# A change to a kernel

A Trainium2 kernel in raw Bass. Each change is traced through the code before it is run; then its result is given, and at the end why.

## The inputs

From the reference program:

~~~python
kernel_name = 'mk_gps_d1_gnn_r8_ea4e23'
~~~

The reference program's inputs, by name, type and shape:

~~~text
x: float32 [12500, 256]
src: int32 [212500]
dst: int32 [212500]
edge_weight: float32 [212500]
L0_gnn_weight: float32 [256, 256]
L0_mix_Wqkv: float32 [768, 256]
L0_mix_ln1_g: float32 [256]
L0_mix_ln1_b: float32 [256]
L0_mix_W1: float32 [256, 256]
L0_mix_b1: float32 [256]
L0_mix_W2: float32 [256, 256]
L0_mix_b2: float32 [256]
L0_mix_ln2_g: float32 [256]
L0_mix_ln2_b: float32 [256]
L0_ffn_attention_mask: float32 [8, 1, 1, 512]
L0_ffn_wr: float32 [256, 1]
L0_ffn_br: float32 [1]
L0_ffn_w1: float32 [256, 1024]
L0_ffn_b1: float32 [1024]
L0_ffn_w2: float32 [1024, 256]
L0_ffn_b2: float32 [256]
~~~

## The kernel

This version passes the check below. Parts that the changes do not touch are left out, as marked.

~~~python
import concourse.bass as bass
from concourse import mybir
from contextlib import ExitStack
import numpy as np
N, C, E, HEADS, HID, NQKV = 12500, 256, 212500, 8, 1024, 768
P = 128
CC = C // P
NT = (N + P - 1) // P
LASTROWS = N - (NT - 1) * P
KEEP = max(1, int(0.5 * N)) - 1
FP = -(-KEEP // (2 * P))
EPS_LN, EPS_ATTN = 1e-5, 1e-6
T = 13
SBE = T * P
NSB = -(-E // SBE)
EPAD = NSB * SBE
ETAIL = E - (NSB - 1) * SBE
PC = 7
S = 2 * PC
NPR = PC * P
V = 6
# ... lines 22 to 36 left out
NG = NT // G
# ... lines 38 to 40 left out
def gps_layer_kernel(nc, x, src, dst, edge_weight, gnn_w, wqkv, ln1_g, ln1_b, w1, b1, w2, b2,
# ... lines 42 to 49 left out
    drel_d = nc.dram_tensor("slot_rows_in_window", [NSB, S * P], BF16).ap()
# ... lines 51 to 58 left out
    with ExitStack() as ctx:
# ... lines 60 to 76 left out
        before = sb("before", [P, P], BF16)
# ... lines 78 to 86 left out
        rowbuf = sb("rowbuf", [P, 2 * S, RW])
# ... lines 88 to 90 left out
        wl = sb("wl", [P, 2, S, 3])
        dslot = sb("dslot", [P, 2, S], I32)
        dsg = sb("dsg", [P, S], I32)
        posf = sb("posf", [P, PC])
        posu = sb("posu", [P, S], U32)
        drw = sb("drw", [S, 2, P], BF16)
        qtab = sb("qtab", [P, PC, 3], BF16)
# ... lines 98 to 129 left out
        metab = half(0, T * V * NSB, tabs).rearrange("p (s t v) -> p s t v", t=T, v=V)
# ... lines 131 to 135 left out
        drb = half(0, 2 * S * P, mb).rearrange("p (k e) -> p k e", k=2)
        oht = half(1792, S * P, mb)
        win = half(2688, 2 * 3 * C, mb).rearrange("p (k f) -> p k f", k=2)
        ohp = half(3456, T * P, mb).rearrange("p (t e) -> p t e", t=T)
        rhs = half(4288, T * S * V, mb).rearrange("p (t s v) -> p t s v", t=T, s=S)
        ohs = half(4834, T * S + 2, mb)[:, 0:T * S].rearrange("p (t s) -> p t s", t=T)
# ... lines 142 to 202 left out
        wts, idx, place, rstd = (part(2560 + k * NT, NT, of=mb) for k in range(4))
        mv = part(2560 + 4 * NT, NT, 2, of=mb)
        scr = part(2560 + 6 * NT, 4 * NT, of=mb)
        ohb = half(2560 + 10 * NT, 4 * NT, mb).rearrange("p (k n) -> p k n", k=4)
        newt_t = part(2560 + 12 * NT, 3, NT, of=mb)
        bits = part(2560 + 15 * NT, 16, 6, of=mb).bitcast(I32)
        hits = part(4200, 3, NT, of=mb)
        minus, twice, tile_b = part(4500, NT, of=mb), part(4600, NT, of=mb), half(4700, NT, mb)
        idl = mb[:, 4760:4760 + 2 * FP + 4].bitcast(U32)
        lid = part(4820, 2 * FP, of=mb)
        wsel, wmask = part(4880, 2, 2, of=mb), part(4884, 2, of=mb)
        LT = NT // G
        lots = half(0, 2 * LT * P, mb).rearrange("p (k t e) -> p k t e", k=2, t=LT)
        spots = half(10752, 2 * FP * NT, acc).rearrange("p (j t) -> p j t", t=NT)
        marks = half(5376, 4 * FP * NT, acc).rearrange("p (a j t) -> p a j t", a=2, t=NT)
        xid = posu[:, 0:4].rearrange("p (s u) -> p s u", s=2)
        x3 = [node[:, 0:GC], tabs[:, 2 * CC * HID:2 * CC * HID + GC]]
        prod = rowflat[:, 0:2 * GC].rearrange("p (s t c) -> p s t c", s=2, t=G)
        x3T, fo, base, fy = (part(4 * C * k, 2, 2 * C) for k in range(4))
        xc = [part(16 * C + s * 2 * RW, 2, RW) for s in range(2)]
# ... lines 223 to 230 stand in the diff
            "padset", "src_in", "dst_in", "ew_in", "wraw_in", "iotas", "consts", "dstep", "pstep"))
        (raw_ready, tab_mm, tab_read, viol_ready, viol_mm, flag_ready) = (sem(n) for n in (
            "raw_ready", "tab_mm", "tab_read", "viol_ready", "viol_mm", "flag_ready"))
        (browr_ready, brow_out, wmix_out, wmix_in, tabs_done) = (sem(n) for n in (
            "browr_ready", "brow_out", "wmix_out", "wmix_in", "tabs_done"))
        browb_in = [sem(f"browb_in{k}") for k in range(QD)]
        (ohT_ready, ht_mm, scan_done, pairs_ready, tri_mm, bias_ready, rts_ready, prod_made, slot_mm) = (
            sem(n) for n in ("ohT_ready", "ht_mm", "scan_done", "pairs_ready", "tri_mm", "bias_ready", "rts_ready",
                             "prod_made", "slot_mm"))
        (slotr_ready, slot_tr, slots_done, g_ready, cs_mm, d_ready, delta_mm, first_ready, first_mm) = (
            sem(n) for n in ("slotr_ready", "slot_tr", "slots_done", "g_ready", "cs_mm", "d_ready", "delta_mm",
                             "first_ready", "first_mm"))
        (meta_ready, gb_ready, gb_out, gb_in, del_ready) = (sem(n) for n in (
            "meta_ready", "gb_ready", "gb_out", "gb_in", "del_ready"))
        cleared, cleared_first, clear_ok = sem("cleared"), sem("cleared_first"), sem("clear_ok")
        xg_in = [sem(f"xg_in{s}") for s in range(2)]
        xg_out = [sem(f"xg_out{s}") for s in range(2)]
        xn_out = [sem(f"xn_out{s}") for s in range(2)]
        (xn_ready, tr_mm, xnT_ready, sup_mm, sup_ready, rest_ready, spl_done) = (sem(n) for n in (
            "xn_ready", "tr_mm", "xnT_ready", "sup_mm", "sup_ready", "rest_ready", "spl_done"))
        (ohs_ready, rhs_ready, perm_mm, w_ready, drel_ready, loc_ready, drelT_mm, drw_ready, g_made, pos_mm,
         pos_read, pos_ready, ohtA_ready, ohtB_ready, exp_mm, row_ready, meta_out, ds_out) = (sem(n) for n in (
             "ohs_ready", "rhs_ready", "perm_mm", "w_ready", "drel_ready", "loc_ready", "drelT_mm", "drw_ready",
             "g_made", "pos_mm", "pos_read", "pos_ready", "ohtA_ready", "ohtB_ready", "exp_mm", "row_ready",
             "meta_out", "ds_out"))
        win_in = [sem(f"win_in{k}") for k in range(2)]
        drw_out = [sem(f"drw_out{k}") for k in range(2)]
# ... lines 258 to 260 left out
        xnTb_in = [sem(f"xnTb_in{u}") for u in range(2)]
        (q_mm, kv_mm, elu_a, elu_v, kv_acc, kvb_ready) = (sem(n) for n in (
            "q_mm", "kv_mm", "elu_parts", "elu_done", "kv_acc", "kvb_ready"))
        q_out = [sem(f"q_out{k}") for k in range(2)]
        (qT_in, xnb_in, x_in, t_mm, x1_ready, x1T_mm, x1T_ready, h_mm, h_ready, y_mm, mix_done) = (sem(n) for n in (
            "qT_in", "xnb_in", "x_in", "t_mm", "x1_ready", "x1T_mm", "x1T_ready", "h_mm", "h_ready", "y_mm",
            "mix_done"))
        fw_in, w_in, w2_in, t_read, xnb_read, xb_ready, y_left = (sem(n) for n in (
            "fw_in", "w_in", "w2_in", "t_read", "xnb_read", "xb_ready", "y_left"))
        rows_left, norm_ready = sem("rows_left"), sem("norm_ready")
        passed, bits_ready = sem("passed"), sem("bits_ready")
        r_in = [sem(f"rows_in{k}") for k in range(KB)]
        (ohw_ready, grp_mm, acc_done, cnt_ready, cnt_mm) = (sem(n) for n in (
            "ohw_ready", "grp_mm", "acc_done", "cnt_ready", "cnt_mm"))
        (x3T_mm, x3T_ready, fh_mm, fh_ready, fy_mm, o_ready) = (sem(n) for n in (
            "x3T_mm", "x3T_ready", "fh_mm", "fh_ready", "fy_mm", "o_ready"))
        sums_ready = sem("sums_ready")
        (rows_ready, norm_set, xid_ready, idu_ready, fo_out, fo_free) = (sem(n) for n in (
            "rows_ready", "norm_set", "xid_ready", "idu_ready", "fo_out", "fo_free"))
        prod_ready, prod_read = sem("prod_ready"), sem("prod_read")
        x3_out = [sem(f"x3_out{s}") for s in range(2)]
# ... lines 282 to 288 stand in the diff
        XT0, FH0 = 1, 2
        TREAD0, FO0, PROD0 = 2, 2, 2 * G
        TAB = 6 + 16
        NA = NT // 2
        FRONT, BACK = 0, 2
        block = ctx.enter_context(nc.Block())
        tiles_of = lambda d: d.rearrange("(t p) c -> t p c", p=P)
        lanes = lambda d: d.rearrange("t p c -> p t c")
        def clear(eng, table, i, done):
            at = eng.value_load(table[0:1, ds(i, 1)], min_val=0, max_val=(NGROUPS - 1) * GS)
            eng.dma_start(rows_d[ds(at, GS), :].rearrange("(p k) f -> p (k f)", p=P), zrow[:, :]).then_inc(done, 16)
        def blocks_of_main(eng, step, chain=None, mixed=0, attention=True):
            if attention:
                with eng.Fori(0, NA // 2) as h:
                    for k in range(2):
                        step(h, k, att=2 * h + k)
            h0 = NA // 2
            step(h0, 0, att=2 * h0, last_att=True)
            step(h0, 1, mix=0, front=True)
            step(h0 + 1, 0, mix=1, front=True, mid=True)
            step(h0 + 1, 1, mix=2, front=True, mid=True, back=True)
            turns = (NA - 5) // 4
            with eng.Fori(0, turns) as g:
                if chain is not None:
# ... lines 313 to 321 left out
            if chain is not None:
# ... lines 323 to 333 left out
        def _(sp):
# ... lines 335 to 359 left out
            def x_load_last(s):
                sp.dma_start(x_g[s][:, 0:G - 1, :], lanes(xr[(NG - 1) * G:NT - 1])).then_inc(xg_in[s], 16)
# ... lines 362 to 381 left out
            def stage_out(s, g, i, more):
# ... lines 383 to 385 left out
                if more:
                    sp.wait_ge(xn_out[s], 16 * (i + 1))
                    sp.sem_inc(passed, 1)
                    more(s, g + 2)
# ... lines 390 to 393 left out
            def head_step(i, more, first=False):
                for s in range(2):
# ... lines 396 to 400 left out
                    stage_out(s, 2 * i + s, i, more)
# ... lines 402 to 405 left out
            with sp.Fori(1, NG // 2 - 2) as i:
                head_step(i, x_load)
            head_step(NG // 2 - 2, lambda s, g: x_load_last(s) if s else x_load(s, g))
            head_step(NG // 2 - 1, None)
            for j in range(2 * NG + 2, NQ):
                for k in range(QD):
                    browb_load(j, k)
            sup_out(1, NG - 1)
            for s in range(2):
                sp.wait_ge(xg_out[s], 32 * (1 + NG // 2))
                sp.wait_ge(xn_out[s], 16 * (NG // 2))
# ... lines 417 to 420 left out
            def rows_in_window(i, k, turn):
                sp.wait_ge(drw_ready, i + 1)
                sp.dma_start(drel_d[ds(i, 1), :].rearrange("a (s e) -> (a s) e", e=P), drw[:, k, :]).then_inc(
                    drw_out[k], 16)
                sp.wait_ge(drw_out[k], 16 * turn)
            def rows_read(i, k):
                sp.dma_start(drb[:, k, :], drel_d[ds(i, 1), :].to_broadcast([P, S * P])).then_inc(drb_in[k], 16)
# ... lines 428 to 439 left out
            def step(h, k, att=None, last_att=False, mix=None, front=False, mid=False, back=False):
                i = 2 * h + k
                static = isinstance(i, int)
                if not static or i + 1 < NSB:
                    sp.wait_ge(exp_mm, EXP0 + PC * i)
                    window(i + 1, 1 - k)
                more = mix is not None and front and not (isinstance(mix, int) and mix == NA - 1)
                if att is not None and not last_att:
                    sp.wait_ge(kv_mm, 2 * att + 1)
                    att_load(0, 2 * att + 2)
                if more:
                    sp.wait_ge(t_mm, mix + 1)
                    qT_load(mix + 1)
                if not static or i + 2 < NSB:
# ... lines 454 to 456 left out
                if att is not None:
                    for c in range(2 if not last_att else CLEARS - 1 - 4 * (NA // 2)):
                        clear(sp, pf_late, 2 * att + c + 1, cleared)
                    if not last_att:
                        sp.wait_ge(kv_mm, 2 * att + 2)
                        att_load(1, 2 * att + 3)
                    sp.wait_ge(elu_v, ELUV0 + 6 * att + 5)
                    sp.dma_start(lanes(qT_d[ds(2 * att, 2)]), qTb[k]).then_inc(q_out[k], 16)
# ... lines 465 to 473 left out
                if more:
                    sp.wait_ge(xnb_read, mix + 1)
                    xnb_load(mix + 1)
                if mid:
                    sp.wait_ge(mix_done, MIX0 + 2 * (mix - 1))
# ... lines 479 to 498 left out
            sp.wait_ge(exp_mm, EXP0 + PC * NSB)
# ... lines 500 to 503 left out
            for k in range(2):
                sp.wait_ge(scat[k], 16 * PC * (NSB // 2))
# ... lines 506 to 528 left out
            with sp.Fori(0, NG // 2 - 1) as i:
                for s in range(2):
                    tail_store(2 * i + s, s)
            tail_store(NG - 2, 0)
            tail_store(NG - 1, 1, last=True)
        @block.gpsimd
        def _(pool):
# ... lines 536 to 539 left out
            pool.sem_inc(rows_left, LEFT0)
# ... lines 541 to 554 left out
            with pool.Fori(0, NG // 2) as i:
# ... lines 556 to 566 left out
            chain.leave(NG // 2)
# ... lines 568 to 579 left out
            def step(h, k, att=None, last_att=False, mix=None, front=False, mid=False, back=False):
# ... lines 581 to 583 left out
                pool.wait_ge(meta_out, i + 1)
# ... lines 585 to 588 left out
                with pool.If(wide > 0):
                    g.tensor_tensor(dsg[:, :], dslot[:, k, :], firstb[:, ds(i, 1)].to_broadcast([P, S]),
                                    ALU.add).then_inc(dsg_ready, 1)
                    pool.wait_ge(dsg_ready, i + 1)
                    pool.wait_ge(row_ready, ROW0 + PC * (i + 1))
                    pool.sem_inc(passed, 1)
                    for s in range(S):
                        r = rowbuf[:, S * k + s, 0:C]
                        g.indirect_dma_start(g3[:, :], None, sup_d,
                                             bass.IndirectOffsetOnAxis(dsg[:, s:s + 1].bitcast(U32), 0)).then_inc(gath, 16)
                        pool.wait_ge(gath, 16 * (S * i + s + 1))
                        pool.sem_inc(passed, 1)
                        g.tensor_tensor(r, g3[:, 0:C], g3[:, C:2 * C], ALU.add).then_inc(gadd, 1)
                        pool.wait_ge(gadd, 2 * (S * i + s) + 1)
                        pool.sem_inc(passed, 1)
                        g.tensor_tensor(r, r, g3[:, 2 * C:3 * C], ALU.add).then_inc(gadd, 1)
                        pool.wait_ge(gadd, 2 * (S * i + s) + 2)
                        pool.sem_inc(passed, 1)
                for c in range(PC):
                    pool.wait_ge(row_ready, ROW0 + PC * i + c + 1)
                    pool.sem_inc(passed, 1)
                    g.indirect_dma_start(pairs_d, bass.IndirectOffsetOnAxis(posu[:, PC * k + c:PC * k + c + 1], 0),
                                         rowbuf[:, S * k + 2 * c:S * k + 2 * c + 2, :].rearrange("p a b -> p (a b)"),
                                         None).then_inc(scat[k], 16)
                    if c == 2 and not first:
                        pool.wait_ge(scat[1 - k], 16 * PC * (h + k))
# ... lines 615 to 629 left out
            pool.wait_ge(mix_done, MIX0 + 2 * NA)
# ... lines 631 to 663 left out
            for s in range(2):
                pool.wait_ge(x3_out[s], 16 * (NG // 2))
                pool.wait_ge(base_out[s], 16 * (NG // 2 + s))
# ... lines 667 to 681 left out
        def _(pe):
            mm, tp = nc.tensor.matmul, nc.tensor.transpose
            pe.sem_inc(exp_mm, EXP0)
# ... lines 685 to 711 left out
            mm(ps[0:1, TRI, POS:POS + 1], tk[:, 0:1], onesf[:, 0:1], start=True, stop=True).then_inc(viol_mm, 1)
            pe.wait_ge(first_ready, 1)
            mm(ps[:, TRI, 0:NSB], onesf[:, :], pball[:, :], start=True, stop=True).then_inc(first_mm, 1)
            def slot_bounds(start, stop):
                for b in range(4):
                    for u in range(2):
                        last = mm(ps[:, SLOT + b, 208 * u:208 * u + 208], zeros_b[:, 0:P], zeros_b[:, :],
                                  start=start and u == 0, stop=stop and u == 1)
                return last
            def kv_bounds(start, stop):
                for u in range(2):
                    last = mm(ps[:, KVA, u * (P + 1):(u + 1) * (P + 1)], zeros_b[:, 0:P], zeros_b[:, 0:P + 1],
# ... lines 724 to 726 left out
            def heads(j, par):
                pe.wait_ge(ohT_ready, QD * (j + 1))
                pe.wait_ge(scan_done, j)
                for t in range(T):
                    last = mm(ps[:, HT, :], ident_h, ohT[:, QD * par:QD * (par + 1), t * P:(t + 1) * P],
                              start=t == 0, stop=t == T - 1)
                last.then_inc(ht_mm, 1)
            def bases(j):
                pe.wait_ge(pairs_ready, j + 1)
                pe.wait_ge(bias_ready, j)
                mm(ps[:, TRI, 0:QD], tri, small[:, 2, :], start=True, stop=True).then_inc(tri_mm, 1)
            def slots(j, k):
                pe.wait_ge(prod_made, 2 * QD + QD * j + k + 1)
                pe.sem_inc(passed, 1)
                for b in range(4):
                    last = mm(ps[:, SLOT + b, 0:416], onecol[:, ds(P - 1 - (QD * j + k), P)],
# ... lines 743 to 751 left out
            def support(i, s, t):
# ... lines 753 to 757 left out
                for c in range(CC):
                    last = mm(ps[:, SUPP, 0:C], xnT_g[s][:, t, c * P:(c + 1) * P], gw_s[:, c, :],
                              start=c == 0, stop=c == CC - 1)
                last.then_inc(sup_mm, 1)
            def quad(j, par, more=True, tile=lambda k: None):
                if more:
                    heads(j + 1, 1 - par)
                for k in range(QD):
                    slots(j, k)
                    if k == QD - 1 and more:
# ... lines 768 to 774 left out
            with pe.Fori(0, NG // 2) as i:
                for s in range(2):
                    xn_transpose(i, s, 0)
                    quad(4 * i + 2 * s, 0, tile=lambda k: support(i, s, k))
                    quad(4 * i + 2 * s + 1, 1, tile=lambda k: support(i, s, QD + k) if QD + k < G else None)
            for j in range(2 * NG, NQ):
                quad(j, j % 2, more=j + 1 < NQ)
            slot_bounds(False, True).then_inc(slot_mm, 1)
            pe.wait_ge(g_ready, 2)
            mm(ps[:, HT, 0:NT], tabl[:, 0, :], tabl[:, 1, 0:NT], start=True, stop=True)
            mm(ps[:, HT, P:P + 1], tri, gcol[:, :], start=True, stop=True).then_inc(cs_mm, 1)
            pe.wait_ge(g_ready, 3)
            mm(ps[0:1, HT, P + 1:P + 2], tabl[:, 13, 0:1], onesf[:, 0:1], start=True, stop=True).then_inc(cs_mm, 1)
            pe.wait_ge(slotr_ready, 4)
            for q in range(4):
                for r in range(min(4, T - 4 * q)):
                    last = tp(ps[:, SLOT + q, r * P:(r + 1) * P], slotr[:, (4 * q + r) * P:(4 * q + r + 1) * P], ident[:, :])
                last.then_inc(slot_tr, 1)
            pe.wait_ge(d_ready, 1)
            mm(ps[:, TRI, 0:NSB], tabl[:, 2, :], tabl[:, 3, :], start=True, stop=True).then_inc(delta_mm, 1)
            pe.wait_ge(slots_done, 4)
            pe.wait_ge(del_ready, 1)
            pe.wait_ge(sup_ready, SUP0 + NT)
            kv_bounds(True, False)
# ... lines 799 to 805 stand in the diff
                pe.wait_ge(drel_ready, i + 1)
                tp(ps[0:S, TP, 0:P], wl[:, k, :, 2], ident[:, :]).then_inc(drelT_mm, 1)
            def positions(i):
                pe.wait_ge(g_made, i + 1)
                pe.sem_inc(passed, 1)
                q = ps[:, TP, POS:POS + 3 * PC]
                mm(q, ident_b[:, :], qtab[:, :, :].rearrange("p c v -> p (c v)"), start=True, stop=False)
                for c in range(PC):
                    last = mm(ps[:, TP, POS + 3 * c:POS + 3 * c + 3], gq[:, c * P:(c + 1) * P],
                              delt[:, ds(i, 1), :].rearrange("p a v -> p (a v)"), start=False, stop=c == PC - 1)
                last.then_inc(pos_mm, 1)
            def expand(h, k, c):
                i = 2 * h + k
                if c == 0:
                    pe.wait_ge(ohtA_ready, i + 1)
# ... lines 821 to 831 stand in the diff
                pe.wait_ge(xnTb_in[u], 16 * (2 * h + k + 1))
                pe.wait_ge(elu_a, 5 * n + 7)
                for m in range(CC):
                    for c in range(CC):
                        last = mm(ps[:, QPS, u * C + m * P:u * C + (m + 1) * P], wqkvT[:, c, m * P:(m + 1) * P],
                                  xnT_b[u][:, c * P:(c + 1) * P], start=c == 0, stop=c == CC - 1)
                last.then_inc(q_mm, 1)
                for c in range(CC):
                    last = mm(ps[:, KVPS + u, :], xnT_b[u][:, c * P:(c + 1) * P], wqkvT[:, c, C:3 * C],
                              start=c == 0, stop=c == CC - 1)
                last.then_inc(kv_mm, 1)
            def kv_sum(n, u):
                pe.wait_ge(elu_v, ELUV0 + 3 * n + 3)
                pe.wait_ge(elu_a, ELUA0 + 5 * n + 5)
                for c in range(CC):
                    last = mm(ps[:, KVA, c * (P + 1):(c + 1) * (P + 1)], kk[:, u, c * P:(c + 1) * P],
                              vext[:, u, c, :], start=False, stop=False)
                last.then_inc(kv_acc, 1)
            def attend(m):
                pe.wait_ge(qT_in, 16 * (m + 1))
                pe.wait_ge(t_read, 2 * m + 2)
                for u in range(2):
                    for c in range(CC):
                        last = mm(ps[:, TPS + u, c * (P + 4):(c + 1) * (P + 4)], qTm[:, u, c * P:(c + 1) * P],
                                  kvb[:, c, :], start=True, stop=True)
                last.then_inc(t_mm, 1)
            def x1_transpose(m):
                pe.wait_ge(x1_ready, X10 + 2 * (m + 1))
                pe.wait_ge(h_ready, H0 + 2 * m)
# ... lines 861 to 864 left out
                last.then_inc(x1T_mm, 1)
            def mlp_up(m):
                pe.wait_ge(x1T_ready, m + 1)
                for o in range(CC):
                    for c in range(CC):
                        last = mm(ps[:, HPS, o * C:(o + 1) * C], w1T[:, c, o * P:(o + 1) * P], x1T[:, c, :],
                                  start=c == 0, stop=c == CC - 1)
                last.then_inc(h_mm, 1)
            def mlp_down(m):
                pe.wait_ge(h_ready, H0 + 2 * (m + 1))
                pe.wait_ge(y_left, m + 1)
                for u in range(2):
                    for o in range(CC):
                        mm(ps[:, YPS, u * C:(u + 1) * C], hT[:, o, u * P:(u + 1) * P], w2T[:, o, :],
                           start=o == 0, stop=False)
                    for c in range(CC):
                        mm(ps[:, YPS, u * C + c * P:u * C + (c + 1) * P], x1T[:, c, u * P:(u + 1) * P], diag_g1[:, c, :],
                           start=False, stop=False)
                    last = mm(ps[:, YPS, u * C:(u + 1) * C], onesf[0:1, :], vec[0:1, B2, :], start=False, stop=True)
                last.then_inc(y_mm, 1)
            def step(h, k, att=None, last_att=False, mix=None, front=False, mid=False, back=False):
                i = 2 * h + k
                static = isinstance(i, int)
                if not static or i + 2 < NSB:
                    pe.wait_ge(w_ready, i + 2)
                    pe.wait_ge(loc_ready, i + 2)
                    perm(i + 2)
                if front:
                    if static and mix == 0:
                        pe.wait_ge(kvb_ready, 1)
                        pe.wait_ge(wmix_in, 16)
                        pe.wait_ge(elu_a, ELUA0 + 5 * NT)
                    attend(mix)
                expand(h, k, 0)
                if mid:
                    x1_transpose(mix - 1)
                expand(h, k, 1)
                if att is not None:
                    qkv(h, k, 2 * att, 0)
                if not static or i + 2 < NSB:
                    pe.wait_ge(pos_read, i + 1)
                    rows_transpose(i + 2, k)
                expand(h, k, 2)
                if mid:
                    mlp_up(mix - 1)
                expand(h, k, 3)
                if att is not None:
                    qkv(h, k, 2 * att + 1, 1)
                if not static or i + 2 < NSB:
                    pe.wait_ge(drw_ready, i + 3)
                if not static or i + 1 < NSB:
                    pe.wait_ge(pos_read, i + 1)
                    positions(i + 1)
                expand(h, k, 4)
                if mid:
                    mlp_down(mix - 1)
                if att is not None:
                    kv_sum(2 * att, 0)
                expand(h, k, 5)
                expand(h, k, 6)
                if att is not None:
                    kv_sum(2 * att + 1, 1)
                if last_att:
                    kv_bounds(False, True).then_inc(kv_acc, 1)
            for i in range(2):
                if i:
                    pe.wait_ge(w_ready, i)
                    pe.wait_ge(loc_ready, i)
                perm(i)
                if i:
                    pe.wait_ge(drw_ready, i)
                rows_transpose(i, i)
            pe.wait_ge(drw_ready, 2)
            positions(0)
            blocks_of_main(pe, step)
            pe.wait_ge(mix_done, MIX0 + 2 * NA)
            pe.wait_ge(row_ready, ROW0 + PC * NSB)
            steps = pe.value_load(meta[0:1, 1:2], min_val=1, max_val=NGMAX // RG + 1)
            with pe.Fori(0, steps) as i:
                for k in range(KB):
                    pe.wait_ge(r_in[k], 16 * (i + 1))
                    pe.wait_ge(sums_ready, KB * i + k + 1)
                    for h in range(2):
                        grp = RG * i + 2 * k + h
                        for t in range(2):
                            pe.wait_ge(ohw_ready, 2 * grp + t + 1)
                            s = 2 * h + t
                            last = mm(ps[:, GRP + k, h * C:(h + 1) * C], ohw[:, k % 2, s * P:(s + 1) * P],
                                      rowbuf[:, BT * k + s, 0:C], start=t == 0, stop=t == 1)
                        last.then_inc(grp_mm, 1)
            with pe.Fori(0, 16) as i:
                pe.wait_ge(cnt_ready, i + 1)
                mm(ps[:, 0, 0:3], ones_b[:, :], cntb[:, :], start=True, stop=True).then_inc(cnt_mm, 1)
            pe.wait_ge(cnt_ready, 17)
            mm(ps[:, 0, 0:NT], ones_b[:, :], ohb[:, 0, 0:NT], start=True, stop=True)
            mm(ps[:, 1, 0:NT], ones_b[:, :], ohb[:, 1, 0:NT], start=True, stop=True)
            mm(ps[:, 2, 0:NT], before[:, :], ohb[:, 1, 0:NT], start=True, stop=True).then_inc(cnt_mm, 1)
            pe.wait_ge(cnt_ready, 18)
            mm(ps[:, 3, 0:NT], ones_b[:, :], ohb[:, 2, 0:NT], start=True, stop=True)
            mm(ps[:, 3, NT:2 * NT], before[:, :], ohb[:, 2, 0:NT], start=True, stop=True).then_inc(cnt_mm, 1)
            for q in range(G):
                pe.wait_ge(cnt_ready, 18 + 3 + q)
                for t in range(LT):
                    i = LT * q + t
                    last = mm(ps[:, 6, 0:4 * FP], lots[:, q % 2, t, :], marks.rearrange("p a j t -> p (a j) t")[:, :, i],
# ... lines 970 to 980 left out
            def ffn_up(i, s):
                pe.wait_ge(x3T_ready, XT0 + i + 1)
                for m in range(HID // P):
                    pe.wait_ge(fh_ready, 8 * i + m + 1)
                    for c in range(CC):
                        last = mm(ps[:, 2 + m % 2, 0:C], fw1_s[:, c, m * P:(m + 1) * P],
                                  x3T[:, s, c * 2 * P:(c + 1) * 2 * P], start=c == 0, stop=c == CC - 1)
                    last.then_inc(fh_mm, 1)
            def ffn_down(i, s, first=False):
# ... lines 990 to 992 left out
                for u in range(2):
                    for m in range(HID // P):
                        last = mm(ps[:, 4 + s, u * C:(u + 1) * C], fhT[:, s, m, u * P:(u + 1) * P], fw2_s[:, m, :],
# ... lines 996 to 1011 left out
        def _(act):
            A = nc.scalar.activation
            act.sem_inc(xnT_ready, XNT0)
            act.sem_inc(sup_ready, SUP0)
            act.sem_inc(row_ready, ROW0)
# ... lines 1017 to 1019 left out
            act.sem_inc(x1_ready, X10)
            act.sem_inc(h_ready, H0)
# ... lines 1022 to 1025 left out
            for job, o in enumerate(wq):
                act.wait_ge(tab_mm, job + 1)
                if job == 4:
                    act.wait_ge(wraw_in, 112)
                    for c in range(CC):
                        last = A(o[:, c * C:(c + 1) * C], ps[:, job % 8, c * C:(c + 1) * C], ACT.Copy,
# ... lines 1032 to 1034 left out
                A(o, ps[:, job % 8, 0:o.shape[1]], ACT.Copy).then_inc(tab_read, 1)
            t3 = lambda a: a.rearrange("p (t s) -> p t s", t=T)
            tables = ((bktA,), (meta6[:, :, 3, :],), (t3(wT), meta6[:, :, 0, :]), (t3(drelT), meta6[:, :, 4, :]))
            for k, outs in enumerate(tables):
                for q in range(4):
                    job, n = 6 + 4 * k + q, min(4, T - 4 * q)
                    act.wait_ge(tab_mm, job + 1)
                    for o in outs:
                        last = A(o[:, 4 * q:4 * q + n, :],
                                 ps[:, job % 8, 0:n * P].rearrange("p (t s) -> p t s", t=n), ACT.Copy)
                    last.then_inc(tab_read, 1)
            def normalise(i, s):
                act.wait_ge(norm_ready, 2 * i + s + 1)
                for t in range(G):
                    A(x_g[s][:, t, :], x_g[s][:, t, :], ACT.Identity, scale=rs[:, t:t + 1],
                      bias=nb[:, t:t + 1]).then_inc(xn_ready, 1)
            def xnT_tile(i, s, t):
# ... lines 1052 to 1054 left out
                A(xnT_g[s][:, t, :], ps[:, TPX, 0:C], ACT.Copy).then_inc(xnT_ready, 1)
            def support(i, s, t):
# ... lines 1057 to 1061 left out
                A(r1t[:, (s * G + t) % 2, :], ps[:, SUPP, 0:C], ACT.Copy)
                A(sup_g[s][:, t, 0:C], ps[:, SUPP, 0:C], ACT.Copy).then_inc(sup_ready, 1)
            def ranks(j, par):
                act.wait_ge(bias_ready, j + 1)
                act.wait_ge(prod_made, QD * (j + 1))
                for k in range(QD):
                    A(rts[:, par, k, :], buf[:, k * P:(k + 1) * P], ACT.Identity,
                      bias=small[:, 3, k:k + 1]).then_inc(rts_ready, 1)
            def group(i, s, more=True):
# ... lines 1071 to 1074 left out
                ranks(4 * i + 2 * s + 1, 1)
                support(i, s, QD)
                if more:
                    normalise(i + s, 1 - s)
                for t in range(QD + 1, G):
                    support(i, s, t)
            normalise(0, 0)
            with act.Fori(0, NG // 2 - 1) as i:
                for s in range(2):
                    group(i, s)
            for s in range(2):
                group(NG // 2 - 1, s, more=s == 0)
            for j in range(2 * NG, NQ):
                ranks(j, j % 2)
            act.wait_ge(slot_mm, SLOT0 + NSB + 1)
            for b in range(4):
                A(slotr[:, 416 * b:416 * (b + 1)], ps[:, SLOT + b, 0:416], ACT.Copy).then_inc(slotr_ready, 1)
            for s in range(2):
                act.wait_ge(xg_out[s], 32 * (1 + NG // 2))
            act.wait_ge(consts, 7)
# ... lines 1095 to 1101 stand in the diff
                A(drw[:, k, :], ps[0:S, TP, 0:P], ACT.Copy).then_inc(drw_ready, 1)
# ... lines 1103 to 1109 stand in the diff
                A(eq[:, u, :], ps[:, QPS, u * C:(u + 1) * C], ACT.Exp).then_inc(elu_a, 1)
                A(rq[:, u, :], ps[:, QPS, u * C:(u + 1) * C], ACT.Relu).then_inc(elu_a, 1)
                act.wait_ge(kv_mm, n + 1)
                A(ek[:, u, :], ps[:, KVPS + u, 0:C], ACT.Exp).then_inc(elu_a, 1)
                A(rk[:, u, :], ps[:, KVPS + u, 0:C], ACT.Relu).then_inc(elu_a, 1)
                act.wait_ge(kv_acc, n + 1)
                A(vext[:, u, :, 0:P], ps[:, KVPS + u, C:2 * C].rearrange("p (c f) -> p c f", c=CC), ACT.Copy,
                  scale=maskc[:, ds(n, 1)]).then_inc(elu_a, 1)
            def step(h, k, att=None, last_att=False, mix=None, front=False, mid=False, back=False):
                i = 2 * h + k
                more = not isinstance(i, int) or i + 2 < NSB
                act.wait_ge(rows_left, i + 1)
                act.wait_ge(loc_ready, i + 1)
                act.wait_ge(w_ready, i + 1)
                act.wait_ge(drel_ready, i + 1)
                A(rowbuf[:, S * k:S * (k + 1), C:RW], wl[:, k, :, 0:2], ACT.Copy).then_inc(meta_out, 1)
                A(dslot[:, k, :], wl[:, k, :, 2], ACT.Copy).then_inc(ds_out, 1)
                if more:
                    act.wait_ge(meta_out, i + 1)
                    place_of(i + 2, k)
                evict(i, k, 0)
                if mid:
                    act.wait_ge(x1T_mm, mix)
                    A(x1T.rearrange("p c r -> p (c r)"), ps[:, XTPS, :], ACT.Copy).then_inc(x1T_ready, 1)
                evict(i, k, 1)
                if att is not None:
                    elu_parts(2 * att, 0)
                if more:
                    act.wait_ge(drw_out[k], 16 * (h + 1))
                    rows_of(i + 2, k)
                evict(i, k, 2)
                if mid:
                    act.wait_ge(h_mm, mix)
                    for m in range(CC):
                        A(hT[:, m, :], ps[:, HPS, m * C:(m + 1) * C], ACT.Gelu,
                          bias=b1_c[:, m:m + 1]).then_inc(h_ready, 1)
                evict(i, k, 3)
                if att is not None:
                    elu_parts(2 * att + 1, 1)
                for c in range(4, PC):
                    evict(i, k, c)
                if front:
                    act.wait_ge(norm_ready, NORM0 + mix + 1)
                    for u in range(2):
                        A(x1[:, u, :], y2[:, u, :], ACT.Identity, scale=rs[:, FRONT + u:FRONT + u + 1],
                          bias=nb[:, FRONT + u:FRONT + u + 1]).then_inc(x1_ready, 1)
                if front and not mid:
                    A(spare[:, :], one[:, :], ACT.Gelu).then_inc(passed, 1)
            act.wait_ge(tabs_done, 1)
            for i in range(2):
                place_of(i, i)
                rows_of(i, i)
            act.wait_ge(w_in, 16 * 6)
            blocks_of_main(act, step)
            def served_copy(i, s):
                act.wait_ge(x3T_mm, i + 1)
                A(x3T[:, s, :], ps[:, 0, :], ACT.Copy).then_inc(x3T_ready, 1)
            def hidden(i, s):
                for m in range(HID // P):
                    act.wait_ge(fh_mm, 8 * i + m + 1)
                    A(fhT[:, s, m, :], ps[:, 2 + m % 2, 0:C], ACT.Gelu_apprx_tanh,
                      bias=fb1_c[:, m:m + 1]).then_inc(fh_ready, 1)
            act.wait_ge(mix_done, MIX0 + 2 * NA)
            steps = act.value_load(meta[0:1, 1:2], min_val=1, max_val=NGMAX // RG + 1)
            with act.Fori(0, steps) as i:
                for k in range(KB):
                    act.wait_ge(grp_mm, GRP0 + RG * i + 2 * k + 2)
                    act.wait_ge(acc_done, RG * i + 2 * k + 2)
                    A(sums[:, k, :], ps[:, GRP + k, :], ACT.Copy).then_inc(sums_ready, 1)
            with act.Fori(0, NG // 2) as i:
                for s in range(2):
                    act.wait_ge(prod_ready, 2 * i + s + 1)
                    for t in range(G):
                        A(prod[:, s, t, :], prod[:, s, t, :], ACT.Copy,
                          accum_out=wts[:, ds(2 * G * i + G * s + t, 1)]).then_inc(prod_read, 1)
            def tail_rows(n, s, first=False):
                if not first:
                    act.wait_ge(x3_out[s], 8 * (n - s))
                for t in range(G):
                    A(rowbuf[:, s * G + t, 0:C], acc[:, ds(n * GC + t * C, C)], ACT.Identity,
                      scale=rstd[:, ds(G * n + t, 1)], bias=minus[:, ds(G * n + t, 1)]).then_inc(rows_ready, 1)
                A(rowbuf[:, s * G:(s + 1) * G, C], wts[:, ds(G * n, G)], ACT.Copy).then_inc(rows_ready, 1)
                if not first:
                    act.wait_ge(base_out[s], 8 * (n - s))
                for t in range(G):
                    A(x3[s][:, t * C:(t + 1) * C], acc[:, ds(n * GC + t * C, C)], ACT.Identity,
# ... lines 1196 to 1199 left out
            with act.Fori(1, NG // 2) as i:
# ... lines 1201 to 1216 left out
        def _(dve):
# ... lines 1218 to 1245 left out
            v.sem_inc(mix_done, MIX0)
# ... lines 1247 to 1274 left out
            v_link(v.tensor_copy(qtab[:, :, 0], lane[:, 0:1].to_broadcast([P, PC])))
            v_link(v.tensor_scalar(qtab[:, :, 1], cols[:, 0:PC], float(P), None, ALU.mult))
# ... lines 1277 to 1361 left out
            with dve.Fori(0, NG // 2 - 1) as i:
# ... lines 1363 to 1367 left out
            chain.leave(NG // 2 - 1)
            for j in range(2 * NG - 4, NQ):
                if j == 2 * NG - 3:
                    group_norm(NG // 2 - 1, 1)
# ... lines 1372 to 1432 left out
            for k, m in enumerate((255, 0xFF00, -65536)):
                v_link(v.tensor_scalar(d2.bitcast(I32), dlt.bitcast(I32), m, None, ALU.bitwise_and))
                v_link(v.tensor_copy(delt[:, :, k], d2.bitcast(I32)))
            v.sem_inc(del_ready, 1)
            gnum = tabl[:, 11, 0:GJ]
            v_link(v.tensor_scalar(gnum, cols[:, 0:GJ], float(P), lane[:, 0:1], ALU.mult, ALU.add))
            v_link(v.tensor_tensor(bcmp, cs.unsqueeze(1).to_broadcast([P, GJ, NT]),
                                   gnum.unsqueeze(2).to_broadcast([P, GJ, NT]), ALU.is_lt))
            v_link(v.tensor_reduce(tabl[:, 12, 0:GJ], bcmp, AX.X, ALU.add))
            v_link(v.tensor_scalar(gb_pj, tabl[:, 12, 0:GJ], float(NT - 1), float(C), ALU.min, ALU.mult))
            v.sem_inc(gb_ready, 1)
            v.sem_inc(tabs_done, 1)
            def prepare(i):
                v.tensor_tensor(ohs, sA[:, :, ds(i, 1)].to_broadcast([P, T, S]),
                                cols[:, 0:S].unsqueeze(1).to_broadcast([P, T, S]), ALU.is_equal).then_inc(ohs_ready, 1)
                v.tensor_tensor(ohp, pA[:, :, ds(i, 1)].to_broadcast([P, T, P]),
                                cols[:, :].unsqueeze(1).to_broadcast([P, T, P]), ALU.is_equal).then_inc(passed, 1)
                dve.wait_ge(ohs_ready, i + 1)
                v.tensor_tensor(rhs, ohs.unsqueeze(3).to_broadcast([P, T, S, V]),
                                metab[:, ds(i, 1), :, :].rearrange("p a t v -> p (a t) v").unsqueeze(2).to_broadcast(
# ... lines 1453 to 1459 stand in the diff
                v.tensor_scalar(gq, qiota, pball[:, ds(i, 1)], None, ALU.is_ge).then_inc(g_made, 1)
            def rows_one_hot(k, a, b):
                return v.tensor_scalar(oht[:, a * P:b * P], drb[:, k, a * P:b * P], lane[:, 0:1], None, ALU.is_equal)
            def places(i, k):
                dve.wait_ge(pos_mm, i + 1)
                v.tensor_reduce(posf[:, :], ps[:, TP, POS:POS + 3 * PC].rearrange("p (c v) -> p c v", v=3), AX.X,
                                ALU.add).then_inc(pos_read, 1)
                dve.wait_ge(pos_read, i + 1)
                v.tensor_copy(posu[:, PC * k:PC * (k + 1)], posf[:, :]).then_inc(pos_ready, 1)
            def elu(n, u, k, turn):
                dve.wait_ge(kv_acc, n + 1)
                v.tensor_copy(vext[:, u, :, P:P + 1],
                              maskc[:, ds(n, 1)].unsqueeze(1).to_broadcast([P, CC, 1])).then_inc(elu_v, 1)
                dve.wait_ge(elu_a, ELUA0 + 5 * n + 2)
                dve.wait_ge(q_out[k], 16 * (turn + 1))
                v.scalar_tensor_tensor(qTb[k][:, u, :], eq[:, u, :], 1.0, rq[:, u, :], ALU.min,
                                       ALU.add).then_inc(elu_v, 1)
                dve.wait_ge(elu_a, ELUA0 + 5 * n + 4)
                v.scalar_tensor_tensor(kk[:, u, :], ek[:, u, :], 1.0, rk[:, u, :], ALU.min,
                                       ALU.add).then_inc(elu_v, 1)
            def kv_blocks():
                dve.wait_ge(kv_acc, KVACC0 + NT + 1)
                for c in range(CC):
                    for h in range(4):
                        q = slice(32 * h, 32 * h + 32)
                        chain.inc(v.tensor_copy(kvb[q, c, 32 * h:32 * h + 32],
                                                ps[q, KVA, c * (P + 1) + 32 * h:c * (P + 1) + 32 * h + 32]))
                        chain.inc(v.tensor_copy(kvb[q, c, P + h:P + h + 1],
                                                ps[q, KVA, c * (P + 1) + P:c * (P + 1) + P + 1]))
# ... lines 1489 to 1500 left out
            def attention(m):
# ... lines 1502 to 1508 left out
                dve.wait_ge(x1_ready, X10 + 2 * m)
# ... lines 1510 to 1542 left out
            def step(h, k, att=None, last_att=False, mix=None, front=False, mid=False, back=False):
                i = 2 * h + k
                static = isinstance(i, int)
                left = NSB if not static else NSB - i
                dve.wait_ge(exp_mm, EXP0 + PC * i)
                rows_one_hot(k, 8, S).then_inc(ohtB_ready, 1)
# ... lines 1549 to 1551 left out
                if left > 2:
                    dve.wait_ge(meta_out, i + 1)
# ... lines 1554 to 1567 left out
                if att is not None:
                    elu(2 * att, 0, k, h)
                if left > 1:
                    dve.wait_ge(drb_in[1 - k], 16 * (h + 1 + k))
                    dve.wait_ge(exp_mm, EXP0 + PC * i + 4)
                    rows_one_hot(1 - k, 0, 8).then_inc(ohtA_ready, 1)
                if att is not None:
                    elu(2 * att + 1, 1, k, h)
# ... lines 1576 to 1593 left out
            dve.wait_ge(exp_mm, EXP0 + PC * NSB)
# ... lines 1595 to 1613 left out
            with dve.Fori(0, NG // 2) as i:
# ... lines 1615 to 1628 left out
            chain.leave(NG // 2)
# ... lines 1630 to 1757 left out
class Chain:
# ... lines 1759 to 1764 left out
        self.before, self.n, self.i, self.per = self.n, 0, i, per
# ... lines 1766 to 1768 left out
    def wait(self):
        at = self.n if self.i is None else self.before + self.i * self.per + self.n
# ... lines 1771 to 1792 left out
~~~

## The check

Each version is built for the chip and then run in the instruction-level simulator with its race detector on. The run must end, and the outputs must be finite and agree with the reference within bounds. A version can fail by a data race, a semaphore race, a deadlock, NaN or inf, wrong values, a read of memory that it has not written, or a refusal by the build. The simulator fills memory that was never written with NaN and refuses most reads of bytes that still belong to an earlier tile.

## Change 1, to the kernel above

~~~diff
--- before.py
+++ after.py
@@ -223,8 +223,10 @@
         fhT = rowflat[:, 0:2 * 8 * 2 * P].rearrange("p (s m r) -> p s m r", s=2, m=HID // P)
         ps = ctx.enter_context(nc.psum_tensor("ps", [P, 8, 512], F32))
         HT, TRI, SLOT, TPX, SUPP = 0, 1, 2, 6, 7
-        PRM, TP, MSG, KVA, QPS, KVPS = 0, 1, 2, 4, 5, 6
+        TP, KVA, QPS, KVPS = 1, 4, 5, 6
         POS = 256
+        sorted_ps = ps[:, TP, P:P + S * V]
+        MSG = (0, 2, 3)
         TPS, XTPS, HPS, YPS = 4, 7, 7, 6
         GRP = 4
         (padset, src_in, dst_in, ew_in, wraw_in, iotas, consts, dstep, pstep) = (sem(n) for n in (
@@ -282,7 +284,7 @@
         base_out = [sem(f"base_out{s}") for s in range(2)]
         xc_in = [sem(f"xc_in{s}") for s in range(2)]
         base_in = [sem(f"base_in{s}") for s in range(2)]
-        EXP0, ROW0, LEFT0, MIX0, X10, H0, NORM0 = PC, 2, 2, 2, 2, 2, NG
+        EXP0, ROW0, LEFT0, MIX0, X10, H0, NORM0 = PC, 3, 2, 2, 2, 2, NG
         ELUA0, ELUV0, KVACC0, QOUT0 = 10, 6, 2, 16
         XNT0, SUP0, SPL0, RTS0, SLOT0, HT0 = 2, 2, 2, QD, QD, 2
         GRP0, SUM0, ACC0 = 2 * KB, KB, 2 * KB
@@ -799,7 +801,7 @@
             def perm(i):
                 pe.wait_ge(rhs_ready, i + 1)
                 for t in range(T):
-                    last = mm(ps[:, PRM, 0:S * V], ohp[:, t, :], rhs[:, t, :, :].rearrange("p s v -> p (s v)"),
+                    last = mm(sorted_ps, ohp[:, t, :], rhs[:, t, :, :].rearrange("p s v -> p (s v)"),
                               start=t == 0, stop=t == T - 1)
                 last.then_inc(perm_mm, 1)
             def rows_transpose(i, k):
@@ -821,11 +823,11 @@
                     pe.wait_ge(win_in[k], 16 * (h + 1))
                 if c == 4:
                     pe.wait_ge(ohtB_ready, i + 1)
-                pe.wait_ge(row_ready, PC * i + c + 1)
+                pe.wait_ge(row_ready, ROW0 + PC * i + c - (1 if k == 0 and c < 2 else 2))
                 for u in range(2):
                     s = 2 * c + u
                     for v in range(3):
-                        last = mm(ps[:, MSG + (k + c) % 2, u * C:(u + 1) * C], oht[:, s * P:(s + 1) * P],
+                        last = mm(ps[:, MSG[(k + c) % 3], u * C:(u + 1) * C], oht[:, s * P:(s + 1) * P],
                                   win[:, k, v * C:(v + 1) * C], start=v == 0, stop=v == 2)
                 last.then_inc(exp_mm, 1)
             def qkv(h, k, n, u):
@@ -1095,7 +1097,7 @@
             def place_of(i, k):
                 act.wait_ge(w_ready, i + 1)
                 act.wait_ge(drel_ready, i + 1)
-                A(wl[:, k, :, 1], ps[:, PRM, 0:S * V].rearrange("p (s v) -> p s v", v=V)[:, :, 3],
+                A(wl[:, k, :, 1], sorted_ps.rearrange("p (s v) -> p s v", v=V)[:, :, 3],
                   ACT.Copy).then_inc(loc_ready, 1)
             def rows_of(i, k):
                 act.wait_ge(drelT_mm, i + 1)
@@ -1103,7 +1105,7 @@
             def evict(i, k, c):
                 act.wait_ge(exp_mm, EXP0 + PC * i + c + 1)
                 A(rowbuf[:, S * k + 2 * c:S * k + 2 * c + 2, 0:C],
-                  ps[:, MSG + (k + c) % 2, :].rearrange("p (t c) -> p t c", t=2), ACT.Copy).then_inc(row_ready, 1)
+                  ps[:, MSG[(k + c) % 3], :].rearrange("p (t c) -> p t c", t=2), ACT.Copy).then_inc(row_ready, 1)
             def elu_parts(n, u):
                 act.wait_ge(elu_v, 3 * n + 3)
                 act.wait_ge(q_mm, n + 1)
@@ -1453,7 +1455,7 @@
                                     [P, T, S, V]), ALU.mult).then_inc(rhs_ready, 1)
             def sorted_meta(i, k):
                 dve.wait_ge(perm_mm, i + 1)
-                m = ps[:, PRM, 0:S * V].rearrange("p (s v) -> p s v", v=V)
+                m = sorted_ps.rearrange("p (s v) -> p s v", v=V)
                 v.tensor_reduce(wl[:, k, :, 2], m[:, :, 4:6], AX.X, ALU.add).then_inc(drel_ready, 1)
                 v.tensor_reduce(wl[:, k, :, 0], m[:, :, 0:3], AX.X, ALU.add).then_inc(w_ready, 1)
             def pair_runs(i):
~~~

### Trace

1. The diff in order.
 - Names: `PRM` (bank 0) goes. `sorted_ps` is bank 1 (`TP`), columns 128 to 211, since S*V = 84. `MSG` becomes banks 0, 2, 3.
 - `ROW0` goes from 2 to 3 (semaphore `row_ready`).
 - `perm` writes `sorted_ps` in bank 1 instead of bank 0.
 - `expand` changes its `row_ready` wait and rotates over three banks.
 - `place_of` (ScalarE) reads `sorted_ps` for `loc_ready`.
 - `evict` (ScalarE) reads the three-bank rotation.
 - `sorted_meta` (VectorE) reads `sorted_ps` for `drel_ready`, then `w_ready`.

2. Columns of bank 1. The row transpose takes 0:128 on S = 14 partitions, `sorted_ps` takes 128:212, and positions take POS = 256 to 276. The bytes are disjoint and the bank holds 512 fp32. The operands stay fp32 PSUM ones, legal for TensorE, ScalarE and VectorE.

3. Do the accumulation groups in bank 1 disturb each other's written bits? `perm` issues 13 matmuls in a row, with start at t=0. `positions` issues its identity matmul with start and then 7 more in a row. TensorE completes matmuls in order, and no group is left open while another starts. Clearing the bank's bits between finished groups changes no data. This closes.

4. Message banks. With n = 7i + c, the rotation index for k=0 is 0,1,2,0,1,2,0, and for k=1 it is 1,2,0,1,2,0,1. The following k=0 block starts 0,1,2 again.
 - k=1, c=0 uses index 1, last used by k=0, c=4, which is distance 3. c=1 takes index 2 after c=5, and c=2 takes index 0 after c=6, also distance 3.
 - The next k=0, c=0 uses index 0, last used by k=1, c=5, distance 2. c=1 uses index 1 after c=6, distance 2. c=2 uses index 2 after k=1, c=4, distance 5.
 
 The wait is `ROW0 + PC * i + c - (1 if k == 0 and c < 2 else 2)`. With `ROW0` = 3 included in the count, it demands n-1 evictions in the short cases and n-2 otherwise. That covers every message up to n-2 or n-3, which matches the distances.

5. First and last trips of that wait. n=0 waits for 2 and n=1 for 3; both are met by the initial increment of 3. n=2 waits for 3, also met. n=7 (k=1, c=0) waits for 8, which is five evictions, so n=4 is out of its bank. n=14 waits for 16, thirteen evictions, so n=12, the earlier user of bank 0, is out. Other printed users say `ROW0 + ...`, so the new offset reaches Pool and the final PE wait. Only ScalarE increments `row_ready`. This closes without deadlock.

6. Earlier and later users of banks 0, 2, 3. PE waits `slots_done` 4 and `del_ready` 1 before the main part. `del_ready` comes after the VectorE work on `dlt`; the exact read of TRI is left out. The later count matmuls in bank 0 follow `pe.wait_ge(row_ready, ROW0 + PC * NSB)`, so all evictions are finished. Nothing is found here.

7. Bank 1 now has more users. Is every PE write in it ordered with the ScalarE and VectorE reads? The Trainium skill's PSUM page says that two different engines on one bank and one 32-partition quadrant collide even at disjoint columns, so the separation in step 2 does not answer this.

8. Prologue, i = 0. PE runs `perm(0)` and increments `perm_mm`. VectorE then runs `sorted_meta(0, 0)`: the first reduce reads `m[:, :, 4:6]` and increments `drel_ready` to 1; the second reads `m[:, :, 0:3]` and increments `w_ready` to 1. PE goes on to `rows_transpose(0, 0)`, whose printed wait is `pe.wait_ge(drel_ready, i + 1)`, that is 1. The transpose `tp(ps[0:S, TP, 0:P], wl[:, k, :, 2], ...)` writes bank 1, partitions 0 to 13.

9. What orders that transpose after the second reduce? `w_ready` 1 is awaited by PE only in the i = 1 trip, under `if i:`. For i = 0 neither `w_ready` nor `loc_ready` is awaited before the transpose. `drel_ready` rises at the first reduce, so the second reduce over all 128 partitions of bank 1 may be running during the transpose. Both touch quadrant 0. Before the change the reduce read bank 0 and the transpose wrote bank 1.

10. The same transpose against `place_of(0, 0)`. ScalarE waits `w_ready` 1 and `drel_ready` 1 and reads `sorted_ps` in bank 1. PE has no wait on `loc_ready` before `tp`, and `place_of` has none on `drelT_mm`. This is a second unordered pair.

11. Prologue, i = 1. PE waits `w_ready` 1 and `loc_ready` 1, then `perm(1)` waits `rhs_ready` 2 and writes bank 1. ScalarE's `rows_of(0, 0)` reads `ps[0:S, TP, 0:P]` and raises `drw_ready` to 1, but the PE wait `pe.wait_ge(drw_ready, i)` stands after `perm(1)`. `loc_ready` 1 comes from the earlier `place_of(0)` and says nothing about `rows_of(0)`. The VectorE order behind `rhs_ready` 2 is left out, so this pair is weaker than the one in step 9.

12. Middle trip of `step`, i = 10. PE starts with `w_ready` 12, `loc_ready` 12 and `perm(12)` in bank 1. The wait for `pos_read` 11, which covers VectorE's `places(10)` read of bank 1, follows only after `expand(h, k, 1)`. The place of `places(10)` in VectorE's order is left out, so no finding rests on it. Later in the trip, `rows_transpose(12, 0)` waits `drel_ready` 13 and `pos_read` 11, but not `w_ready` 13 or `loc_ready` 13. The intervening `expand` waits on `row_ready` do not cover the second reduce either. ScalarE runs `place_of(i + 2, k)` ahead of its evictions. An eviction wait may imply it for some messages, but the prologue has no such message at all.

13. Last trips: for i + 2 >= NSB no new `perm` or row transpose is issued, so the hazard lies in the prologue and in the earlier trips.

14. Ranking. The three-bank rotation is sound by its counts. The first fault met is in the prologue: the PE transpose into bank 1 is ordered only after the `drel_ready` reduce, while the `w_ready` reduce and `place_of` still read that bank and quadrant. The missing order exists on every schedule, and an access check that works by bank should report it before any value is compared. The forecast is a data race in the form of a PSUM bank conflict.

Verdict before the run: it fails with a data race (chance of passing: 5 in 100).

### Result

The version failed with a data race.

~~~text
PsumBankConflict: PSUM bank conflict (core 0): PE WRITE(ps) and the earlier DVE READ(ps) both use PSUM bank 1, partitions 0-31, and nothing orders them: the earlier instruction is DVE instruction #983 and engine PE is only synchronized with DVE instructions through #982.
Prior Instruction I-15824 : DVE TensorReduce out=[dt.float32@wl_set:[[84, 128], [3, 14]]] in=[dt.float32@ps_set+640:[[4096, 128], [6, 14], [1, 3]]] op=AluOpType.add axis=AxisListType.X  update:S[w_ready]++1
Current Instruction I-9554 :  PE Matmult wait:S[drel_ready]>=1 out=[dt.float32@ps_set+512:[[4096, 14], [1, 128]]] in=[dt.float32@ident_set:[[128, 128], [1, 128]], dt.float32@wl_set+2:[[84, 128], [3, 14]]] start_tensor_calc=True stop_tensor_calc=True is_transpose=True tile_size=(128, 32) tile_position=(0, 0)  update:S[drelT_mm]++1
~~~

## Trying a fix

Step 9 found it: DVE #983, I-15824, is the `w_ready` reduce; PE's I-9554 is the transpose, synchronized only through #982, the `drel_ready` reduce. The patch also orders steps 10 to 12: `loc_ready`, `drw_ready` before `perm(1)`, `pos_read` before `perm(i + 2)`.

~~~diff
--- before.py
+++ after.py
@@ -807,4 +807,6 @@
             def rows_transpose(i, k):
                 pe.wait_ge(drel_ready, i + 1)
+                pe.wait_ge(w_ready, i + 1)
+                pe.wait_ge(loc_ready, i + 1)
                 tp(ps[0:S, TP, 0:P], wl[:, k, :, 2], ident[:, :]).then_inc(drelT_mm, 1)
             def positions(i):
@@ -891,4 +893,5 @@
                     pe.wait_ge(w_ready, i + 2)
                     pe.wait_ge(loc_ready, i + 2)
+                    pe.wait_ge(pos_read, i + 1)
                     perm(i + 2)
                 if front:
@@ -905,5 +908,4 @@
                     qkv(h, k, 2 * att, 0)
                 if not static or i + 2 < NSB:
-                    pe.wait_ge(pos_read, i + 1)
                     rows_transpose(i + 2, k)
                 expand(h, k, 2)
@@ -933,7 +935,6 @@
                     pe.wait_ge(w_ready, i)
                     pe.wait_ge(loc_ready, i)
+                    pe.wait_ge(drw_ready, i)
                 perm(i)
-                if i:
-                    pe.wait_ge(drw_ready, i)
                 rows_transpose(i, i)
             pe.wait_ge(drw_ready, 2)
~~~

Each PE write into bank 1 now follows the printed ScalarE and VectorE reads of it, and those reads no longer overlap each other across engines. The main risk is a deadlock: if VectorE runs `places(i)` only after `sorted_meta(i + 2)`, the earlier `pos_read` wait can never be met. That order is left out, but `places(i)` likely stands earlier. No count changes, so passing is likely. Chance of passing: 77 in 100.

The patched version passed the check.

The run confirms that the reported pair is ordered and that the feared deadlock does not occur; the patched version was not run on a chip. The patch cures the fault and keeps the change whole. Its `w_ready` wait in `rows_transpose` is implied by the `loc_ready` one. Taking `pos_read` before `perm(i + 2)` rules out any overlap of the PSUM read in `places(i)` with that `perm` and the first two `expand` calls. Its safety was a guess at left-out lines, and no hunk was tested alone.

## Why change 1 failed

The deciding rule comes from the Trainium skill's PSUM page: ordering goes by bank and 32-partition quadrant, not by address. In the earlier passing kernel both reduces read `PRM`, bank 0, so the transpose shared no bank with them. By that page a TensorE write overlapping a VectorE read there raises `PSUM_COLLISION`, ends with status 1004 and mostly corrupts the read, so the fault is real on a chip whenever the two overlap.

The trace in hindsight. Step 9 decided it, naming the exact pair; step 7 supplied the rule. The bank distances and waits of steps 4 and 5 recount correctly.

Step 12's "may imply it for some messages" was a needless hedge. Before `rows_transpose(i + 2, k)`, the last eviction wait, in `expand(h, k, 1)`, reaches at most message 7i - 1, so it covers no eviction of block i and hence not `place_of(i + 2, k)`.

The failing run settles step 9 only. Steps 10, 11 and 12 describe further pairs that no run reported on their own. The patched version orders all of them, so its pass does not show which of the added waits beyond the reported pair the check would have demanded. Steps 6, 11 and 12 touched left-out lines.

To carry over. When a PSUM region moves into a bank that already has users, check every pair of accesses there by two different engines among TensorE, VectorE and ScalarE, reads against reads included, that share a 32-partition quadrant of the bank. Where one helper issues two reads with separate semaphores, check that the writer is ordered after the later one too.
